# A change to a kernel

A Trainium2 kernel in Tile for eight cores. Each change is traced through the code before it is run; then its result is given, and at the end why.

## The inputs

From the reference program:

~~~python
kernel_name = 'mk_macaron_d1_jaxref_r4_137a34'
_drawn_inputs = setup_float32
def setup_float32(seed: int=0):
    np.random.seed(seed)
    _w = jnp.asarray
    def _L0_attn_setup():
        import jax, jax.numpy as jnp
        import numpy as np
        B, N, C = (4, 1370, 256)
        H, DH = (16, C // 16)
        N_ROPE = 1369
        def _rotate_half(x):
            x1, x2 = jnp.split(x, 2, axis=-1)
            return jnp.concatenate([-x2, x1], axis=-1)
        def _rope_apply(x, sin, cos):
            return x * cos + _rotate_half(x) * sin
        key = jax.random.key(0)
        ks = jax.random.split(key, 7)
        return {'x': jax.random.normal(ks[0], (B, N, C), dtype=jnp.float32), 'sin': jax.random.normal(ks[1], (N_ROPE, DH), dtype=jnp.float32), 'cos': jax.random.normal(ks[2], (N_ROPE, DH), dtype=jnp.float32), 'w_qkv': jax.random.normal(ks[3], (C, 3 * C), dtype=jnp.float32) * C ** (-0.5), 'b_qkv': jax.random.normal(ks[4], (3 * C,), dtype=jnp.float32) * 0.02, 'w_proj': jax.random.normal(ks[5], (C, C), dtype=jnp.float32) * C ** (-0.5), 'b_proj': jax.random.normal(ks[6], (C,), dtype=jnp.float32) * 0.02}
    _L0_attn_in = _L0_attn_setup()
    def _L0_ffn_setup():
        import jax, jax.numpy as jnp
        import numpy as np
        B, T, D, F_FF, E, TOP_K = (8, 512, 256, 1024, 8, 2)
        CAP_FACTOR = 1.25
        key = jax.random.key(0)
        ks = jax.random.split(key, 7)
        s = 0.02
        return {'x': jax.random.normal(ks[0], (B, T, D), dtype=jnp.float32), 'w_router': jax.random.normal(ks[1], (D, E), dtype=jnp.float32) * s, 'b_router': jnp.zeros((E,), dtype=jnp.float32), 'w1': jax.random.normal(ks[2], (E, D, F_FF), dtype=jnp.float32) * s, 'b1': jnp.zeros((E, F_FF), dtype=jnp.float32), 'w2': jax.random.normal(ks[3], (E, F_FF, D), dtype=jnp.float32) * s, 'b2': jnp.zeros((E, D), dtype=jnp.float32)}
    _L0_ffn_in = _L0_ffn_setup()
    _d = {'L0_attn_x': _L0_attn_in['x'], 'L0_attn_sin': _L0_attn_in['sin'], 'L0_attn_cos': _L0_attn_in['cos'], 'L0_attn_w_qkv': _L0_attn_in['w_qkv'], 'L0_attn_b_qkv': _L0_attn_in['b_qkv'], 'L0_attn_w_proj': _L0_attn_in['w_proj'], 'L0_attn_b_proj': _L0_attn_in['b_proj'], 'L0_ffn_w_router': _L0_ffn_in['w_router'], 'L0_ffn_b_router': _L0_ffn_in['b_router'], 'L0_ffn_w1': _L0_ffn_in['w1'], 'L0_ffn_b1': _L0_ffn_in['b1'], 'L0_ffn_w2': _L0_ffn_in['w2'], 'L0_ffn_b2': _L0_ffn_in['b2']}
    _x0 = _d['L0_attn_x']
    _d['L0_attn_x'] = jax.random.normal(jax.random.fold_in(jax.random.key(0), 1), (2, 2048, 256), dtype=_x0.dtype)
    del _x0
    return _d
def setup_float32(seed=0):
    import zlib
    import numpy as np
    out = dict(_drawn_inputs(seed))
    spreads = {'L0_ffn_b_router': (0.0, 0.1), 'L0_ffn_b1': (0.0, 0.318), 'L0_ffn_b2': (0.0, 0.1)}
    factors = {}
    for name, (base, spread) in spreads.items():
        noise = np.random.default_rng([zlib.crc32(name.encode()), seed]).standard_normal(out[name].shape)
        drawn = base * np.exp(spread * noise) if base else spread * noise
        out[name] = jnp.asarray(drawn.astype(out[name].dtype))
    for name, factor in factors.items():
        out[name] = (out[name] * factor).astype(out[name].dtype)
    return out
def setup_inputs():
    return {k: jnp.asarray(v).astype(jnp.bfloat16) for k, v in setup_float32(0).items()}
~~~

## The kernel

This version passes the check below. Parts that the changes do not touch are left out, as marked.

~~~python
import numpy as np
import ml_dtypes
import concourse.bass as bass
from concourse import mybir
from concourse.kernels.custom_comms.mesh import tile_mesh_allgather_device, tile_mesh_alltoall_device
from contextlib import nullcontext
from concourse.libnrt import PhysicalAddress, get_dma_mask_from_physical, logical_to_physical_core_id
BF = mybir.dt.bfloat16
F32 = mybir.dt.float32
U32 = mybir.dt.uint32
ALU = mybir.AluOpType
ACTF = mybir.ActivationFunctionType
AX = mybir.AxisListType
GROUPS = [list(range(8))]
CAP = 640
def input_shard_spec():
    return {}
NS = 112
SAFE = (75.0 * 4.0) ** 2
# ... lines 20 to 25 stand in the diff
    ustrict = (p[:, None] < p[None, :]).astype(np.float32)
    ones = np.ones((128, 128))
    perm = ((p[:, None] == p[None, :] + 16) & (p[None, :] % 32 < 16)).astype(np.float32)
    bsel = np.zeros((128, 8))
    for r in range(128):
        bsel[r, (r // 32) + (0 if r % 32 < 16 else 4)] = 1.0
    return np.concatenate([ident, ustrict, ones, perm, bsel], axis=1).astype(ml_dtypes.bfloat16)
def kernel(tc, ins, outs):
    nc = tc.nc
    x, out = ins["L0_attn_x"][:], outs[0][:]
    V, A, P, T, SP = nc.vector, nc.scalar, nc.gpsimd, nc.tensor, nc.sync
    pid = nc.sync.partition_id()
# ... lines 38 to 40 left out
    iota_d = nc.inline_tensor(np.repeat(np.arange(1.0, NS + 1), 8)[None, :].astype(ml_dtypes.bfloat16), name="ciota")
    pre_d = nc.inline_tensor(np.concatenate([np.ones((679, 16)), np.zeros((679, 16))], axis=1).astype(ml_dtypes.bfloat16), name="cpre")
    mk_d = nc.inline_tensor((np.arange(8)[None, :] < np.arange(8)[:, None]).astype(ml_dtypes.bfloat16), name="mkc")
    with (
        tc.sbuf_pool(name="w", bufs=1) as wp,
        tc.sbuf_pool(name="sb", bufs=1) as sb,
        tc.sbuf_pool(name="rot", bufs=2) as rp,
# ... lines 48 to 51 left out
        tc.manual_schedule(engines={ENG_PE, mybir.EngineType.SP}),
    ):
        def ps_big(dtype=F32):
            return big.tile([128, 1024], dtype, name="psb", tag="big")
        def ps_acc():
            return accp.tile([128, 512], F32, name="psa", tag="acc")
        xb = sb.tile([128, 4, 256], BF, name="xb")
        xv = x.rearrange("b n d -> (b n) d").rearrange("(i p c) d -> c p i d", c=8, p=128)
        SP.dma_start(out=xb[:], in_=xv[bass.ds(pid, 1)].squeeze(0))
        wrb = wp.tile([128, 2, 8], BF, name="wrb")
        A.dma_start(out=wrb[:], in_=ins["L0_ffn_w_router"][:].rearrange("(k p) e -> p k e", p=128))
        cb = wp.tile([128, 520], BF, name="cb")
        A.dma_start(out=cb[:], in_=cb_d[:, :])
        ident, ustrict, ones, perm = (cb[:, k * 128:(k + 1) * 128] for k in range(4))
        bsel = cb[:, 512:520]
        identf = wp.tile([128, 128], F32, name="identf")
        P.tensor_copy(out=identf[:], in_=ident)
        brt = wp.tile([128, 8], BF, name="brt")
        A.dma_start(out=brt[:], in_=ins["L0_ffn_b_router"][:].partition_broadcast(128))
        io8 = wp.tile([128, 42], F32, name="io8")
        A.dma_start(out=io8[:], in_=sm_d[:, :])
# ... lines 73 to 75 left out
        SP.dma_start(out=maskc[:], in_=mk_d[bass.ds(pid, 1), :].squeeze(0).partition_broadcast(128))
        iotaE = wp.tile([128, NS, 8], BF, name="iotaE")
        SP.dma_start(out=iotaE[:].rearrange("p s e -> p (s e)"), in_=iota_d[0, :].partition_broadcast(128))
# ... lines 79 to 82 left out
        def load_expert(e, gate=None):
            d = SP.dma_start(out=w1t[e], in_=ins["L0_ffn_w1"][e].rearrange("(k p) f -> p k f", p=128))
            if gate is not None:
                tc.add_manual_dep(d.ins, gate.ins.name, mybir.DependencyInfo(mybir.DependencyClass.Sync, mybir.DependencyReason.DATA), reason="weights behind the choice exchange")
            SP.dma_start(out=w2t[e], in_=ins["L0_ffn_w2"][e].rearrange("(c p) d -> p c d", p=128))
        b1r = wp.tile([64, 128], BF, name="b1r")
        b2t = wp.tile([128, 8, 256], BF, name="b2t")
        wqkv = wp.tile([128, 2, 768], BF, name="wqkv")
        bqkv = wp.tile([1, 768], BF, name="bqkv")
        bpt = wp.tile([1, 256], BF, name="bpt")
        wpj = wp.tile([128, 4, 256], BF, name="wpj")
        csd = dp.tile([2048, 32], BF, name="csd")
# ... lines 95 to 101 stand in the diff
            SP.dma_start(out=csd[0:679, :], in_=pre_d[:, :])
            SP.dma_start(out=csd[679:2048, 0:16], in_=ins["L0_attn_cos"][:, :])
            SP.dma_start(out=csd[679:2048, 16:32], in_=ins["L0_attn_sin"][:, :])
        def late_loads(gate):
            for e in range(1, 8):
                load_expert(e, gate)
                gate = None
# ... lines 109 to 111 left out
            SP.dma_start(out=csn[:], in_=csv[bass.ds(pid, 1)].squeeze(0))
            SP.dma_start(out=bpt[:], in_=ins["L0_attn_b_proj"][:].unsqueeze(0))
            wpv = ins["L0_attn_w_proj"][:].rearrange("(g h d) c -> h d g c", g=4, h=4)
            for h in range(4):
                SP.dma_start(out=wpj[32 * h:32 * h + 16, :, :], in_=wpv[h])
        mhalf = wp.tile([128, 4], F32, name="mhalf")
        P.memset(mhalf[:], -0.5)
# ... lines 119 to 125 stand in the diff
            w = ps_big()
            for _ in range(n):
                T.matmul(w[:, 0:512], lhsT=src[:, 0:128], rhs=src[:, 0:512], start=True, stop=True)
        pcs0 = ps_acc()
        for k in range(2):
            T.matmul(pcs0[:, 0:8], lhsT=ones, rhs=wrb[:, k, :], start=(k == 0), stop=(k == 1))
        wc = wp.tile([128, 2, 8], F32, name="wc")
        V.scalar_tensor_tensor(out=wc[:], in0=pcs0[:, 0:8].unsqueeze(1).to_broadcast([128, 2, 8]), scalar=-1.0 / 256, in1=wrb[:], op0=ALU.mult, op1=ALU.add)
        wch = wp.tile([128, 2, 8], BF, name="wch")
        V.tensor_copy(out=wch[:], in_=wc[:])
        wcl = wp.tile([128, 2, 8], BF, name="wcl")
        V.tensor_tensor(out=wcl[:], in0=wc[:], in1=wch[:], op=ALU.subtract)
        def stats(src, i, mv):
            st = rp.tile([128, 6], F32, name="st", tag="st")
            V.bn_stats(out=st[:], in_=src[:, i, :])
            V.bn_aggr(out=mv[:, i, :], in_=st[:])
        def rstd(mv, rs, sl):
            n = len(range(*sl.indices(4)))
            V.tensor_scalar(out=rs[:, sl], in0=mv[:, sl, 1], scalar1=1e-5, scalar2=None, op0=ALU.add)
            P.tensor_tensor(out=rs[:, sl], in0=rs[:, sl], in1=mhalf[:, 0:n], op=ALU.pow)
        class St:
            pass
        def alloc_state(nm):
            s = St()
            for n_, sh, dt_ in (("mv", [128, 4, 2], F32), ("rs", [128, 4], F32), ("lg", [128, 4, 8], F32), ("mx", [128, 4, 8], F32), ("ix", [128, 4, 8], U32),
                                ("ixf", [128, 4, 2], F32), ("m0", [128, 4, 8], BF), ("m1", [128, 4, 8], BF), ("mm", [128, 4, 8], BF),
# ... lines 152 to 166 stand in the diff
                    for k in range(2):
                        T.transpose(out=pt[:, (j * 2 + k) * 128:(j * 2 + k + 1) * 128], in_=src[:, i, k * 128:(k + 1) * 128], identity=ident)
                for q, cp in enumerate(cps):
                    cp(out=xt[:, q * n * 128:(q + 1) * n * 128], in_=pt[:, q * n * 128:(q + 1) * n * 128])
            for i in tl:
# ... lines 172 to 185 stand in the diff
            V.tensor_tensor(out=lg[:, sl, :], in0=lg[:, sl, :], in1=brt[:].unsqueeze(1).to_broadcast(sh), op=ALU.add)
            for i in tl:
                V.max(out=mx[:, i, :], in_=lg[:, i, :])
            for i in tl:
                V.max_index(out=ix[:, i, :], in_max=mx[:, i, :], in_values=lg[:, i, :])
            V.tensor_copy(out=s.ixf[:, sl, :], in_=ix[:, sl, 0:2])
            V.tensor_tensor(out=s.m0[:, sl, :], in0=iota8[:, 0:n, :], in1=s.ixf[:, sl, 0:1].to_broadcast(sh), op=ALU.is_equal)
            V.tensor_tensor(out=s.m1[:, sl, :], in0=iota8[:, 0:n, :], in1=s.ixf[:, sl, 1:2].to_broadcast(sh), op=ALU.is_equal)
            s.last = V.tensor_tensor(out=s.mm[:, sl, :], in0=s.m0[:, sl, :], in1=s.m1[:, sl, :], op=ALU.add)
        def side(s, src, tl, gate=None):
            n = len(tl)
            sl = slice(tl[0], tl[-1] + 1, tl[1] - tl[0])
            sh = [128, n, 8]
            def after(ins, what):
                if what is not None:
                    tc.add_manual_dep(ins.ins, what.ins.name, mybir.DependencyInfo(mybir.DependencyClass.NoSync, mybir.DependencyReason.DATA), reason="behind the critical chain")
            after(V.tensor_tensor(out=s.gt[:, sl, :], in0=s.lg[:, sl, :], in1=s.mx[:, sl, 0:1].to_broadcast(sh), op=ALU.subtract), s.last)
            for q, i in enumerate(tl):
                after(V.tensor_scalar(out=s.xn[:, i, :], in0=src[:, i, :], scalar1=s.mv[:, i, 0:1], scalar2=s.rs[:, i:i + 1], op0=ALU.subtract, op1=ALU.mult), s.last if q < 2 else gate)
            s.exp = A.activation(out=s.gt[:, sl, :], in_=s.gt[:, sl, :], func=ACTF.Exp)
            after(V.tensor_reduce(out=s.gs[:, sl], in_=s.gt[:, sl, :], axis=AX.X, op=ALU.add), gate)
            V.reciprocal(out=s.gs[:, sl], in_=s.gs[:, sl])
            V.tensor_tensor(out=s.gt[:, sl, :], in0=s.gt[:, sl, :], in1=s.gs[:, sl].unsqueeze(2).to_broadcast(sh), op=ALU.mult)
# ... lines 209 to 216 left out
        def experts(xn, wb, fin, cnt, slow, hooks={}):
# ... lines 218 to 230 left out
            ST = sb.tile([128, 4, 8, 128], BF, name="ST", tag="ST")
            def st_build(i):
                pst = accp.tile([128, 1024], BF, name="psst", tag="acc")
                for e in range(8):
                    T.transpose(out=pst[:, e * 128:(e + 1) * 128], in_=Sw[:, i, :, e], identity=ident)
                if i % 2 == 0:
                    V.tensor_copy(out=ST[:NS, i], in_=pst[:NS].rearrange("p (e t) -> p e t", e=8))
                else:
                    A.copy(out=ST[:NS, i], in_=pst[:NS].rearrange("p (e t) -> p e t", e=8))
            hsb, gl = {}, {}
            def w1_stage(e):
                h = ps_big()
                hv = h[:].rearrange("p (c s) -> p c s", s=128)
                hsb[e] = rp.tile([128, 8, NS], F32, name="hsb", tag="hsb")
                gl[e] = rp.tile([128, 8, NS], BF, name="gl", tag="gl")
                for c in range(8):
                    for k in range(2):
                        T.matmul(hv[:, c, 0:NS], lhsT=w1t[e][:, k, c * 128:(c + 1) * 128], rhs=bufT[k][(0, 0, 1, 1, 2, 2, 2, 2)[e]][:, (0, 1, 0, 1, 0, 1, 2, 3)[e], :], start=(k == 0), stop=(k == 1))
                for q in range(2):
                    V.tensor_tensor(out=hsb[e][:, 4 * q:4 * q + 4, :], in0=hv[:, 4 * q:4 * q + 4, 0:NS], in1=b1c[:, e * 8 + 4 * q:e * 8 + 4 * q + 4].unsqueeze(2).to_broadcast([128, 4, NS]), op=ALU.add)
                    last_gelu[0] = A.activation(out=gl[e][:, 4 * q:4 * q + 4, :], in_=hsb[e][:, 4 * q:4 * q + 4, :], func=ACTF.Gelu)
            w1_stage(0)
            w1_stage(1)
            st_build(0)
            st_build(1)
            y = []
            obs = {}
            def w2_stage(e):
# ... lines 259 to 269 stand in the diff
                if e == 1:
                    st_build(2)
                    st_build(3)
                if e in hooks:
# ... lines 274 to 286 stand in the diff
            kw_ = rp.tile([128, 4], BF, name="kw", tag="kw")
            V.tensor_copy(out=kw_[:], in_=wb[:, :, bass.ds(e, 1)].squeeze(2))
            w1s = SS[:, 1024:3072].rearrange("p (k f) -> p k f", k=2)
            V.tensor_copy(out=w1s, in_=w1all[:, bass.ds(e, 1)].squeeze(1))
            w2s = SS[:, 3072:5120].rearrange("p (c f) -> p c f", c=8)
            V.tensor_copy(out=w2s, in_=w2all[:, bass.ds(e, 1)].squeeze(1))
            b1s = sb.tile([128, 8], F32, name="b1s", tag="b1s")
            V.tensor_copy(out=b1s[:], in_=b1c[:].rearrange("p (e c) -> p e c", c=8)[:, bass.ds(e, 1)].squeeze(1))
            b2s = SS[:, 6912:7168]
            V.tensor_copy(out=b2s, in_=b2t[:, bass.ds(e, 1)].squeeze(1))
            Se = SS[:, 0:1024].rearrange("p (w i s) -> p w i s", w=2, i=4)
            V.memset(Se, 0.0)
            V.tensor_tensor(out=Se[:, 0, :, 0:NS], in0=iotaE[:, :, 0].unsqueeze(1).to_broadcast([128, 4, NS]), in1=ks[:].unsqueeze(2).to_broadcast([128, 4, NS]), op=ALU.is_equal)
            V.tensor_tensor(out=Se[:, 1, :, 0:NS], in0=Se[:, 0, :, 0:NS], in1=kw_[:].unsqueeze(2).to_broadcast([128, 4, NS]), op=ALU.mult)
# ... lines 301 to 303 left out
            be = SS[:, 6656:6912].rearrange("p (k s) -> p k s", k=2)
# ... lines 305 to 307 left out
            STe = SS[:, 6144:6656].rearrange("p (i t) -> p i t", i=4)
# ... lines 309 to 313 left out
            ge = SS[:, 5120:6144].rearrange("p (c s) -> p c s", c=8)
            for c in range(8):
                A.activation(out=ge[:, c, :], in_=hv[:, c, :], func=ACTF.Gelu, bias=b1s[:, c:c + 1])
            for c in range(8):
                T.matmul(pm[:, 0:256], lhsT=ge[:, c, :], rhs=w2s[:, c, :], start=(c == 0), stop=(c == 7))
            oe = rp.tile([128, 256], BF, name="oe", tag="oe")
            V.tensor_tensor(out=oe[:], in0=pm[:, 0:256], in1=b2s, op=ALU.add)
            for i in range(4):
                T.matmul(pm[:, i * 256:(i + 1) * 256], lhsT=STe[:, i, :], rhs=oe[:], start=True, stop=True)
            V.tensor_tensor(out=acc[:], in0=acc[:], in1=pm[:].rearrange("p (i d) -> p i d", i=4), op=ALU.add)
        def ffn(s, src, acc, fin, nm, last_tl, warm_src, after_recv=None, mid=lambda: None, wrap=nullcontext, finish=None, **kw):
            mm, gt, gs, xn = s.mm, s.gt, s.gs, s.xn
            mall = sb.tile([128, 8, 32], BF, name="mall", tag="mall")
            tile_mesh_allgather_device(tc, mall[:], mm[:].rearrange("p i e -> p (i e)"), "R p f -> S p R f", replica_groups=GROUPS)
            rhs2 = sb.tile([128, 4, 16], BF, name="rhs2", tag="rhs2")
            V.tensor_copy(out=rhs2[:, :, 8:16], in_=mm[:])
            warm(11, warm_src)
            with nc.allow_low_precision(reason="small integer counts, exact in bf16"):
                gate = V.tensor_reduce(out=rhs2[:, :, 0:8], in_=mall[:].rearrange("p c (i e) -> p i e c", e=8), axis=AX.X, op=ALU.add)
            side(s, src, last_tl, gate)
# ... lines 334 to 340 stand in the diff
            r2 = rhs2[:].rearrange("p i e -> p (i e)")
            T.matmul(pp[:, 0:64], lhsT=ustrict, rhs=r2, start=True, stop=False, skip_group_check=True)
            T.matmul(pp[:, 16:64], lhsT=ones, rhs=r2[:, 0:48], start=False, stop=False, skip_group_check=True)
            T.matmul(pp[:, 32:64], lhsT=ones, rhs=r2[:, 0:32], start=False, stop=False, skip_group_check=True)
            T.matmul(pp[:, 48:64], lhsT=ones, rhs=r2[:, 0:16], start=False, stop=False, skip_group_check=True)
            ppv = pp[:, 0:64].rearrange("p (i e) -> p i e", e=16)
            for c in range(8):
                T.matmul(ppv[:, :, 0:8], lhsT=ident, rhs=mym[:, c, :].rearrange("p (i e) -> p i e", e=8), start=False, stop=(c == 7), skip_group_check=True)
            kp = sb.tile([128, 4, 8], BF, name="kp", tag="kp")
            V.scalar_tensor_tensor(out=kp[:], in0=ppv[:, :, 0:8], scalar=CAP - 0.5, in1=mm[:], op0=ALU.is_lt, op1=ALU.mult)
            warm(3, warm_src)
            pcnt = ps_acc()
            for i in range(4):
                T.matmul(pcnt[:, 0:8], lhsT=ones, rhs=kp[:, i, :], start=(i == 0), stop=(i == 3))
            warm(2, warm_src)
            key = sb.tile([128, 4, 8], BF, name="key", tag="key")
            V.scalar_tensor_tensor(out=key[:], in0=ppv[:, :, 8:16], scalar=1.0, in1=kp[:], op0=ALU.add, op1=ALU.mult)
            keyf = sb.tile([128, 4, 8], F32, name="keyf", tag="keyf")
            build_s(key)
            V.scalar_tensor_tensor(out=keyf[:], in0=ppv[:, :, 8:16], scalar=1.0, in1=kp[:], op0=ALU.add, op1=ALU.mult)
            W = sb.tile([128, 4, 8], F32, name="W", tag="W")
            V.tensor_tensor(out=W[:], in0=gt[:], in1=kp[:], op=ALU.mult)
            V.tensor_reduce(out=gs[:], in_=W[:], axis=AX.X, op=ALU.add)
            V.tensor_scalar(out=gs[:], in0=gs[:], scalar1=1e-6, scalar2=None, op0=ALU.max)
            V.reciprocal(out=gs[:], in_=gs[:])
            wb = sb.tile([128, 4, 8], BF, name="wb", tag="wb")
            V.scalar_tensor_tensor(out=wb[:], in0=W[:], scalar=0.5, in1=gs[:].unsqueeze(2).to_broadcast([128, 4, 8]), op0=ALU.mult, op1=ALU.mult)
            def slow():
                with tc.If(ovf[0] > NS):
                    pm = ps_big()
                    with tc.For_i(0, 4):
                        V.tensor_scalar(out=keyf[:], in0=keyf[:], scalar1=float(-NS), scalar2=None, op0=ALU.add)
                        with tc.For_i(0, 8) as e:
                            one_expert(e, xn, keyf, wb, acc, pm)
                    P.memset(Sw[:, :, NS:128, :], 0.0)
            with wrap() as cc:
                experts(xn, wb, fin, pcnt[0:1, 0:8], slow, hooks={7: mid}, **kw)
                if finish:
                    finish(cc)
        last_gelu = [None]
        sa = alloc_state("a")
        x1 = sb.tile([128, 4, 256], F32, name="x1")
        xta = front_a(sa, xb, [0, 1, 2, 3], False, (A.copy, A.copy))
        front_b(sa, [0, 1, 2, 3], xta, False)
        b1c = wp.tile([128, 64], F32, name="b1c")
# ... lines 386 to 391 stand in the diff
        bqr = wp.tile([1, 4, 128], BF, name="bqr")
        csr = wp.tile([128, 2, 2, 8, 16], BF, name="csr")
        bcol = wp.tile([128, 8], F32, name="bcol")
        cst = wp.tile([128, 2, 256], BF, name="cst")
        def regroup(dst, dstr, src):
            for g in range(4):
                s = src.rearrange("p (q g h d) -> p g h q d", q=2, g=4, h=4)[:, g]
                d = dst[:, g].rearrange("p (h q d) -> p h q d", h=4, q=2)
# ... lines 400 to 403 left out
        def qkv_prep_pool(gate):
            late_loads(gate)
            A.copy(out=x1[:], in_=xb[:])
# ... lines 407 to 409 left out
            P.tensor_copy(out=csr[:], in_=csn[:].rearrange("p u (s d) -> p u s d", s=2).unsqueeze(3).to_broadcast([128, 2, 2, 8, 16]))
        def qkv_prep_pe():
            pbias = ps_big()
            for g in range(4):
                T.matmul(pbias[:, g:g + 1], lhsT=bqk[0:1, g, :], rhs=ones[0:1, 0:1], start=True, stop=True)
                T.matmul(pbias[:, 4 + g:5 + g], lhsT=bqr[0:1, g, :], rhs=ones[0:1, 0:1], start=True, stop=True)
# ... lines 416 to 418 left out
            A.copy(out=bcol[:], in_=pbias[:, 0:8])
            A.copy(out=cst[:], in_=pbias[:, 512:1024].rearrange("p (s j) -> p s j", s=2))
        mv1 = sb.tile([128, 4, 2], F32, name="mv1")
        rs1 = sb.tile([128, 4], F32, name="rs1")
        xn1 = sb.tile([128, 4, 256], BF, name="xn1", tag="hi")
        xnT = sb.tile([128, 2, 2, 256], BF, name="xnT", tag="lo")
        snd, rcv, kz, v1 = [], [], [], []
        for u in range(2):
            snd.append(sb.tile([128, 8, 192], BF, name=f"snd{u}"))
# ... lines 428 to 461 stand in the diff
                for k in range(2):
                    T.transpose(out=ptb[:, k * 256 + b * 128:k * 256 + (b + 1) * 128], in_=xn1[:, 2 * b + u, k * 128:(k + 1) * 128], identity=ident)
            (V.tensor_copy if u else A.copy)(out=xnT[:, u], in_=ptb[:, 0:512].rearrange("p (k t) -> p k t", k=2))
        def send_pair(u):
            tile_mesh_alltoall_device(tc, rcv[u][:], snd[u][:], replica_groups=GROUPS)
            P.tensor_copy(out=v1[u][:, :, :, 0:16], in_=rcv[u][:, :, 128:192].rearrange("p r (a d) -> p r a d", d=16))
        def v_part(u, b, hold={}):
            if b == 0:
                hold[u] = ps_acc()
            pv = hold[u]
            T.matmul(pv[:, b * 256:(b + 1) * 256], lhsT=ones[0:1, :], rhs=bqkv[0:1, 512:768], start=(b == 0), stop=False, skip_group_check=True)
            for k in range(2):
                T.matmul(pv[:, b * 256:(b + 1) * 256], lhsT=xnT[:, u, k, b * 128:(b + 1) * 128], rhs=wqkv[:, k, 512:768], start=False, stop=(k == 1), skip_group_check=True)
            if b == 1:
                (V.tensor_copy if u else A.copy)(out=snd[u][:].rearrange("p (b g) f -> p b g f", b=2)[:, :, :, 128:192], in_=pv[:].rearrange("p (b g d) -> p b g d", b=2, g=4))
        def qk_part(u, g):
            pq = ps_acc()
            for w_, o_ in ((wqk, 0), (wqr, 256)):
                for k in range(2):
                    T.matmul(pq[:, o_:o_ + 256], lhsT=w_[:, k, g, :], rhs=xnT[:, u, k, :], start=(k == 0), stop=(k == 1))
            qa = rp.tile([128, 2, 128], BF, name="qa1", tag="qa1")
            qr = rp.tile([128, 2, 128], BF, name="qr1", tag="qr1")
            for q, d_ in ((0, qa), (1, qr)):
                V.scalar_tensor_tensor(out=d_[:], in0=pq[:, q * 256:(q + 1) * 256].rearrange("p (b j) -> p b j", b=2), scalar=bcol[:, 4 * q + g:4 * q + g + 1], in1=cst[:, q:q + 1, u * 128:(u + 1) * 128].to_broadcast([128, 2, 128]), op0=ALU.add, op1=ALU.mult)
            P.tensor_tensor(out=snd[u][:].rearrange("p (b g) f -> p g b f", b=2)[:, g, :, 0:128], in0=qa[:], in1=qr[:], op=ALU.add)
        def qkv_pair(u):
            sv = snd[u][:].rearrange("p (b g) f -> p g b f", b=2)
            cv = [cst[:, w:w + 1, u * 128:(u + 1) * 128] for w in range(2)]
            for gp in range(2):
                pqa = ps_big()
                pqr = ps_big() if gp else [ps_acc(), ps_acc()]
                for gg in range(2):
# ... lines 494 to 496 left out
                    for w_, d_ in ((wqk, da), (wqr, dr)):
                        for k in range(2):
                            T.matmul(d_, lhsT=w_[:, k, g, :], rhs=xnT[:, u, k, :], start=(k == 0), stop=(k == 1))
                qa = rp.tile([128, 2, 2, 128], BF, name="qa", tag="qa")
                qr = rp.tile([128, 2, 2, 128], BF, name="qr", tag="qr")
                for gg in range(2):
                    g = gp * 2 + gg
                    dr = pqr[:, gg * 512:gg * 512 + 256] if gp else pqr[gg][:, 0:256]
                    A.activation(out=qa[:, gg], in_=pqa[:, gg * 512:gg * 512 + 256].rearrange("p (b j) -> p b j", b=2), func=ACTF.Identity, bias=bcol[:, g:g + 1])
                    V.scalar_tensor_tensor(out=qr[:, gg], in0=dr.rearrange("p (b j) -> p b j", b=2), scalar=bcol[:, 4 + g:5 + g], in1=cv[1].to_broadcast([128, 2, 128]), op0=ALU.add, op1=ALU.mult)
                V.tensor_tensor(out=qa[:].rearrange("p g b j -> p (g b) j"), in0=qa[:].rearrange("p g b j -> p (g b) j"), in1=cv[0].to_broadcast([128, 4, 128]), op=ALU.mult)
                V.tensor_tensor(out=sv[:, gp * 2:gp * 2 + 2, :, 0:128], in0=qa[:], in1=qr[:], op=ALU.add)
            for b in range(2):
                v_part(u, b)
            send_pair(u)
        def kz_part(u, a, b, cp, alloc=ps_acc):
            pk = alloc()
            n = (b - a) * 128
            T.matmul(pk[:, 0:n], lhsT=perm, rhs=rcv[u][:, a:b, 0:128], start=True, stop=True)
            cp(out=kz[u][:, a:b, :], in_=pk[:, 0:n].rearrange("p (r j) -> p r j", j=128))
# ... lines 517 to 523 stand in the diff
        tr_pair(1)
        qk_part(1, 0)
# ... lines 526 to 533 stand in the diff
        oaccs = {}
        oqs = [sb.tile([128, 16, 32], BF, name=f"oq{q}") for q in range(2)]
        for q in range(2):
            P.memset(oqs[q][:], 0.0)
        def qk_mm(scs, kcol, q):
            for h in range(4):
                T.matmul(scs[h // 2][:, (h % 2) * 512:(h % 2 + 1) * 512], lhsT=kcol[32 * h:32 * h + 32, :], rhs=q[32 * h:32 * h + 32], start=True, stop=True)
        def queries(qb):
            return rcv[qb // 2][:, :, (qb % 2) * 64:(qb % 2 + 1) * 64]
        def qk_stage(qb, kt):
            scs = [ps_big(), ps_big()]
            qk_mm(scs, kz[kt // 8][:, kt % 8, :], queries(qb))
            return scs
        def exp_stage(scs):
            pes = []
            for pr in range(2):
                pe = ppool.tile([128, 1024], BF, name="pe", tag="pe")
                A.activation(out=pe[:], in_=scs[pr][:], func=ACTF.Exp, scale=0.25)
                pes.append(pe)
            return pes
        sq = SS[:, 0:2048].rearrange("p (u r j) -> p u r j", u=2, r=8)
        nm = sb.tile([8, 5], F32, name="nm")
        def norm_chunk(c):
            pn = ps_acc()
# ... lines 558 to 571 left out
        def true_max(pes_last):
            pm, pa = ps_big(), ps_acc()
# ... lines 574 to 625 left out
        def pv_stage(qb, kt, pes):
# ... lines 627 to 629 left out
            for h in range(4):
                T.matmul(oaccs[qb][32 * h:32 * h + 32, :], lhsT=v1[u][:, r, h, :], rhs=pes[h // 2][:, (h % 2) * 512:(h % 2 + 1) * 512],
                         start=(kt == 0), stop=(kt == 15), skip_group_check=True)
        def normalise(qb):
            os_ = rp.tile([128, 16, 32], F32, name="os", tag="os")
            V.transpose(out=os_[:].rearrange("p a b -> p (a b)"), in_=oaccs[qb][:])
            rd = rp.tile([128, 16], F32, name="rd", tag="rd")
            V.reciprocal(out=rd[:], in_=os_[:, :, 16])
            oq = oqs[qb % 2]
            V.tensor_tensor(out=oq[:, :, 0:16], in0=os_[:, :, 0:16], in1=rd[:].unsqueeze(2).to_broadcast([128, 16, 16]), op=ALU.mult)
            on = rp.tile([128, 8, 64], BF, name="on", tag="on")
            V.transpose(out=on[:].rearrange("p r j -> p (r j)"), in_=oq[:].rearrange("p a b -> p (a b)"))
            tile_mesh_alltoall_device(tc, ro[:, :, qb * 64:(qb + 1) * 64], on[:], replica_groups=GROUPS)
        def proj_parts(u):
            parts = []
            for b in range(2):
                i, hold = 2 * b + u, {}
                def first(b=b, hold=hold):
                    hold["pj"] = ps_acc()
                    T.matmul(hold["pj"][:, 0:256], lhsT=ones[0:1, :], rhs=bpt[:], start=True, stop=False)
                def one(g, b=b, i=i, hold=hold):
                    T.matmul(hold["pj"][:, 0:256], lhsT=ro[:, b * 4 + g, u * 128:(u + 1) * 128], rhs=wpj[:, g, :], start=False, stop=(g == 3))
                    if g == 3:
                        V.tensor_tensor(out=x2[:, i, :], in0=x1[:, i, :], in1=hold["pj"][:, 0:256], op=ALU.add)
                parts += [first] + [lambda g=g, one=one: one(g) for g in range(4)]
# ... lines 655 to 675 stand in the diff
                pv_stage(*prev)
                if prev[1] == 15:
# ... lines 678 to 686 stand in the diff
                norm_chunk(kt - 8)
            if (qb, kt) == (0, 13):
# ... lines 689 to 703 stand in the diff
        xtd = front_a(sc_, x2, [1, 3], True, (A.copy, A.copy))
        front_b(sc_, [1, 3], xtd, True)
        oall = [sb.tile([128, 8, 256], BF, name=f"oall{i}", tag=("oall0", "oall1", "ro", "v1all")[i]) for i in range(4)]
        ov = out.rearrange("b n d -> (b n) d").rearrange("(i p c) d -> i p c d", c=8, p=128)
        order = (0, 2, 1, 3)
        lands = [oall[i][:, 1:8, :] for i in order]
        def send_out(cc):
            for arm in tc.SwitchCoreId([mybir.EngineType.Pool, mybir.EngineType.SP, mybir.EngineType.Activation], n=128):
# ... lines 712 to 725 stand in the diff
~~~

## The check

Each version is built for the chip and then run in the instruction-level simulator with its race detector on. The run must end, and the outputs must be finite and agree with the reference within bounds. A version can fail by a data race, a semaphore race, a deadlock, NaN or inf, wrong values, a read of memory that it has not written, or a refusal by the build. The simulator fills memory that was never written with NaN and refuses most reads of bytes that still belong to an earlier tile. Tile gives a tile its slot at its first write; tiles of one tag take their slots in the order in which the code first writes them, while other ready work may be reordered; a deadlock over slots is found when the kernel is built.

## Change 1, to the kernel above

~~~diff
--- before.py
+++ after.py
@@ -20,6 +20,9 @@
 ENG_PE = mybir.EngineType.PE
 def phys(logical):
     return PhysicalAddress.from_phys(logical_to_physical_core_id(logical))
+def mask_bits(src, dst):
+    mask = get_dma_mask_from_physical(src, dst)
+    return [b for b in range(16) if mask >> b & 1]
 def _consts():
     p = np.arange(128)
     ident = np.eye(128)
@@ -95,7 +98,9 @@
         csn = wp.tile([128, 2, 32], BF, name="csn")
         SP.dma_start(out=b1r[:], in_=ins["L0_ffn_b1"][:].rearrange("e (c f) -> (e c) f", c=8))
         load_expert(0)
-        SP.dma_start(out=b2t[:].rearrange("p e d -> p (e d)"), in_=ins["L0_ffn_b2"][:].rearrange("e d -> (e d)").partition_broadcast(128))
+        SS = sb.tile([128, 8192], BF, name="SS")
+        b2r = SS[0:1, 0:2048]
+        SP.dma_start(out=b2r, in_=ins["L0_ffn_b2"][:].rearrange("e d -> (e d)").unsqueeze(0))
         def qkv_loads():
             SP.dma_start(out=wqkv[:], in_=ins["L0_attn_w_qkv"][:].rearrange("(k p) f -> p k f", p=128))
             SP.dma_start(out=bqkv[:], in_=ins["L0_attn_b_qkv"][:].unsqueeze(0))
@@ -119,7 +124,6 @@
         P.memset(wpj[:], 0.0)
         v1all = sb.tile([128, 2, 8, 4, 32], BF, name="v1all", tag="v1all")
         P.memset(v1all[:], 1.0)
-        SS = sb.tile([128, 8192], BF, name="SS")
         S, Sw = (SS[:, o_:o_ + 4096].rearrange("p (i s e) -> p i s e", i=4, e=8) for o_ in (0, 4096))
         P.memset(Sw[:, :, NS:128, :], 0.0)
         def warm(n, src):
@@ -152,15 +156,23 @@
                                 ("gt", [128, 4, 8], F32), ("gs", [128, 4], F32), ("xn", [128, 4, 256], BF), ("lo", [128, 4, 256], BF), ("hi", [128, 4, 256], BF)):
                 setattr(s, n_, sb.tile(sh, dt_, name=n_ + nm, tag=n_))
             return s
+        def wide_parts(src, tl, xt, cps):
+            parts = []
+            for j, i in enumerate(tl):
+                def one(k, j=j, i=i, hold={}):
+                    if k == 0:
+                        hold[j] = ps_acc()
+                    T.transpose(out=hold[j][:, k * 128:(k + 1) * 128], in_=src[:, i, k * 128:(k + 1) * 128], identity=identf[:])
+                    if k == 1:
+                        cps[j](out=xt[:, j * 256:(j + 1) * 256], in_=hold[j][:, 0:256])
+                parts += [lambda one=one: one(0), lambda one=one: one(1)]
+            return parts
         def front_a(s, src, tl, wide, cps):
             n = len(tl)
             xt = sb.tile([128, n * 256], F32 if wide else BF, name="xt", tag=f"xt{n}")
             if wide:
-                for j, i in enumerate(tl):
-                    pt = ps_acc()
-                    for k in range(2):
-                        T.transpose(out=pt[:, k * 128:(k + 1) * 128], in_=src[:, i, k * 128:(k + 1) * 128], identity=identf[:])
-                    cps[j](out=xt[:, j * 256:(j + 1) * 256], in_=pt[:, 0:256])
+                for f_ in wide_parts(src, tl, xt, cps):
+                    f_()
             else:
                 pt = ps_big(BF)
                 for j, i in enumerate(tl):
@@ -172,14 +184,19 @@
                 stats(src, i, s.mv)
             rstd(s.mv, s.rs, slice(tl[0], tl[-1] + 1, tl[1] - tl[0]))
             return xt
-        def front_b(s, tl, xt, wide):
+        def logit_parts(n, xt, ws, pl):
+            seq = [(w_, k) for w_ in ws for k in range(2)]
+            def one(j, q):
+                w_, k = seq[q]
+                T.matmul(pl[:, j * 8:(j + 1) * 8], lhsT=xt[:, (j * 2 + k) * 128:(j * 2 + k + 1) * 128], rhs=w_[:, k, :], start=(q == 0), stop=(q == len(seq) - 1))
+            return [lambda j=j, q=q: one(j, q) for j in range(n) for q in range(len(seq))]
+        def front_b(s, tl, xt, wide, pl=None):
             n = len(tl)
             sl = slice(tl[0], tl[-1] + 1, tl[1] - tl[0])
-            pl = ps_acc()
-            seq = [(w_, k) for w_ in ((wc,) if wide else (wch, wcl)) for k in range(2)]
-            for j in range(n):
-                for q, (w_, k) in enumerate(seq):
-                    T.matmul(pl[:, j * 8:(j + 1) * 8], lhsT=xt[:, (j * 2 + k) * 128:(j * 2 + k + 1) * 128], rhs=w_[:, k, :], start=(q == 0), stop=(q == len(seq) - 1))
+            if pl is None:
+                pl = ps_acc()
+                for f_ in logit_parts(n, xt, (wc,) if wide else (wch, wcl), pl):
+                    f_()
             lg, mx, ix = s.lg, s.mx, s.ix
             sh = [128, n, 8]
             V.tensor_tensor(out=lg[:, sl, :], in0=pl[:, 0:8 * n].rearrange("p (i e) -> p i e", e=8), in1=s.rs[:, sl].unsqueeze(2).to_broadcast(sh), op=ALU.mult)
@@ -259,11 +276,11 @@
                 o = ps_big()
                 for c in range(8):
                     T.matmul(o[:NS, 0:256], lhsT=gl[e][:, c, :], rhs=w2t[e][:, c, :], start=(c == 0), stop=(c == 7))
-                obs[e] = rp.tile([128, 256], BF, name="ob", tag="ob")
+                obs[e] = snd[e // 6][:].rearrange("p r f -> p (r f)")[:, (e % 6) * 256:(e % 6 + 1) * 256]
                 V.tensor_tensor(out=obs[e][:NS], in0=o[:NS, 0:256], in1=b2t[:NS, e, :], op=ALU.add)
-            def comb(e):
-                for i in (0, 2, 1, 3):
-                    T.matmul(y[i % 2][:, (i // 2) * 256:(i // 2) * 256 + 256], lhsT=ST[:NS, i, e, :], rhs=obs[e][:NS], start=(e == 0 and i < 2), stop=(e == 7), skip_group_check=True)
+            def comb(e, hf):
+                for b in range(2):
+                    T.matmul(y[hf][:, b * 256:(b + 1) * 256], lhsT=ST[:NS, 2 * b + hf, e, :], rhs=obs[e][:NS], start=(e == 0 and b == 0), stop=(e == 7), skip_group_check=True)
             for e in range(8):
                 if e >= 1 and e + 1 < 8:
                     w1_stage(e + 1)
@@ -274,13 +291,19 @@
                     hooks[e]()
                 w2_stage(e)
                 if e == 1:
-                    y += [ps_acc(), ps_acc()]
+                    y.append(ps_acc())
                 if e:
-                    comb(e - 1)
+                    comb(e - 1, 0)
                 if e == 3:
                     slow()
-            comb(7)
-            fin(y)
+            y.append(ps_acc())
+            comb(0, 1)
+            comb(1, 1)
+            comb(7, 0)
+            fin(0, y[0])
+            for e in range(2, 8):
+                comb(e, 1)
+            fin(1, y[1])
         def one_expert(e, xn, keyf, wb, acc, pm):
             ks = rp.tile([128, 4], BF, name="ks", tag="ks")
             V.tensor_copy(out=ks[:], in_=keyf[:, :, bass.ds(e, 1)].squeeze(2))
@@ -334,7 +357,7 @@
             gl_ = A.preload_act_table(ACTF.Gelu)
             tc.add_manual_dep(gl_.ins, s.exp.ins.name, mybir.DependencyInfo(mybir.DependencyClass.NoSync, mybir.DependencyReason.DATA), reason="table switch after the gate exponentials")
             if after_recv:
-                after_recv(gate)
+                after_recv(s.last)
             mym = sb.tile([128, 8, 32], BF, name="mym", tag="mym")
             P.tensor_tensor(out=mym[:], in0=mall[:], in1=maskc[:].unsqueeze(2).to_broadcast([128, 8, 32]), op=ALU.mult)
             pp = ps_acc()
@@ -386,6 +409,13 @@
         pb1 = ps_big(BF)
         T.transpose(out=pb1[:, 0:64], in_=b1r[:], identity=ident[0:64, 0:64])
         V.tensor_copy(out=b1c[:], in_=pb1[:, 0:64])
+        b2f = b2t[:].rearrange("p e d -> p (e d)")
+        for q in range(2):
+            pb2 = ps_big()
+            for hf in range(2):
+                o_ = q * 1024 + hf * 512
+                T.matmul(pb2[:, hf * 512:(hf + 1) * 512], lhsT=ones[0:1, :], rhs=b2r[0:1, o_:o_ + 512], start=True, stop=True)
+            A.copy(out=b2f[:, q * 1024:(q + 1) * 1024], in_=pb2[:])
         wqk = wp.tile([128, 2, 4, 128], BF, name="wqk")
         wqr = wp.tile([128, 2, 4, 128], BF, name="wqr")
         bqk = wp.tile([1, 4, 128], BF, name="bqk")
@@ -428,34 +458,22 @@
             rcv.append(sb.tile([128, 8, 192], BF, name=f"rcv{u}"))
             kz.append(sb.tile([128, 8, 128], BF, name=f"kz{u}"))
             v1.append(v1all[:, u])
-        def fin_a(y):
-            def add(i):
-                V.tensor_tensor(out=x1[:, i, :], in0=x1[:, i, :], in1=y[i % 2][:, (i // 2) * 256:(i // 2) * 256 + 256], op=ALU.add)
-            def bn(i):
-                st = rp.tile([128, 6], F32, name="st", tag=f"st{i}")
-                V.bn_stats(out=st[:], in_=x1[:, i, :])
-                return st
-            def agg(u, sts):
+        def fin_a(u, y):
+            with tc.manual_schedule(engines={mybir.EngineType.DVE}):
+                sts = []
+                for i in (u, u + 2):
+                    V.tensor_tensor(out=x1[:, i, :], in0=x1[:, i, :], in1=y[:, (i // 2) * 256:(i // 2) * 256 + 256], op=ALU.add)
+                for i in (u, u + 2):
+                    sts.append(rp.tile([128, 6], F32, name="st", tag=f"st{i}"))
+                    V.bn_stats(out=sts[-1][:], in_=x1[:, i, :])
                 for i, st in zip((u, u + 2), sts):
                     V.bn_aggr(out=mv1[:, i, :], in_=st[:])
                 rstd(mv1, rs1, slice(u, 4, 2))
-            def norm(u):
                 for i in (u, u + 2):
                     V.tensor_scalar(out=xn1[:, i, :], in0=x1[:, i, :], scalar1=mv1[:, i, 0:1], scalar2=rs1[:, i:i + 1], op0=ALU.subtract, op1=ALU.mult)
-            with tc.manual_schedule(engines={mybir.EngineType.DVE}):
-                add(0)
-                add(2)
-                s0 = [bn(0), bn(2)]
-                agg(0, s0)
-                add(1)
-                add(3)
-                norm(0)
-                s1 = [bn(1), bn(3)]
-                agg(1, s1)
-                norm(1)
-        def fin_c(y):
-            for i in (0, 2, 1, 3):
-                V.tensor_tensor(out=oall[i][:, 0, :], in0=x2[:, i, :], in1=y[i % 2][:, (i // 2) * 256:(i // 2) * 256 + 256], op=ALU.add)
+        def fin_c(u, y):
+            for i in (u, u + 2):
+                V.tensor_tensor(out=oall[i][:, 0, :], in0=x2[:, i, :], in1=y[:, (i // 2) * 256:(i // 2) * 256 + 256], op=ALU.add)
         def tr_pair(u):
             ptb = ps_big(BF)
             for b in range(2):
@@ -517,7 +535,7 @@
         ffn(sa, xb, x1, fin_a, "a", [0, 1, 2, 3], xta, after_recv=qkv_prep_pool, mid=qkv_prep_pe)
         pl_ = A.preload_act_table_set("exp_and_others")
         tc.add_manual_dep(pl_.ins, last_gelu[0].ins.name, mybir.DependencyInfo(mybir.DependencyClass.Sync, mybir.DependencyReason.DATA), reason="table switch after the last gelu")
-        warm(10, xta)
+        warm(6, xta)
         tr_pair(0)
         warm(2, xta)
         qkv_pair(0)
@@ -526,8 +544,6 @@
         qk_part(1, 1)
         with tc.high_priority(offset=200):
             kz_part(0, 0, 2, A.copy, ps_big)
-            kz_part(0, 2, 5, V.tensor_copy, ps_big)
-            kz_part(0, 5, 8, V.tensor_copy)
         ro = sb.tile([128, 8, 256], BF, name="ro", tag="ro")
         x2 = sb.tile([128, 4, 256], F32, name="x2")
         sc_ = alloc_state("c")
@@ -655,21 +671,32 @@
             return parts
         steps = [(qb, kt) for qb in range(4) for kt in range(16)]
         fill = []
+        def nop():
+            pass
         def spare():
             if fill:
                 fill.pop(0)()
         def sq_part(u):
             P.tensor_tensor(out=sq[:, u], in0=rcv[u][:, :, 0:128], in1=rcv[u][:, :, 0:128], op=ALU.mult)
-        def early_front():
-            front_b(sc_, [0, 2], xtc[0], True)
+        def early_stats():
+            for i in (0, 2):
+                stats(x2, i, sc_.mv)
+            rstd(sc_.mv, sc_.rs, slice(0, 3, 2))
+        early = {}
+        def early_alloc():
+            early["pl"] = ps_acc()
+            early["parts"] = logit_parts(2, early["xt"], (wc,), early["pl"])
+        def early_choice():
+            front_b(sc_, [0, 2], early["xt"], True, early["pl"])
             side(sc_, x2, [0, 2])
-        xtc = []
         prev = None
         for (qb, kt) in steps:
             if (qb, kt) == (1, 0):
                 with tc.If(safe == 0):
                     true_max(prev[2])
             scs = qk_stage(qb, kt)
+            if (qb, kt) == (0, 0):
+                kz_part(0, 2, 5, V.tensor_copy)
             pes = exp_stage(scs)
             spare()
             if prev is not None:
@@ -678,9 +705,9 @@
                     normalise(prev[0])
             spare()
             if (qb, kt) == (0, 0):
-                fill += [lambda: qk_part(1, 2), lambda: None, lambda: qk_part(1, 3), lambda: None, lambda: v_part(1, 0), lambda: v_part(1, 1), lambda: send_pair(1)]
+                fill += [lambda: kz_part(0, 5, 8, V.tensor_copy), lambda: qk_part(1, 2), nop, lambda: qk_part(1, 3), nop, lambda: v_part(1, 0), nop, lambda: v_part(1, 1), lambda: send_pair(1)]
             if (qb, kt) == (0, 4):
-                fill += [lambda: kz_part(1, 0, 3, V.tensor_copy), lambda: None, lambda: kz_part(1, 3, 5, V.tensor_copy), lambda: None, lambda: kz_part(1, 5, 8, V.tensor_copy)]
+                fill += [lambda: kz_part(1, 0, 3, V.tensor_copy), nop, lambda: kz_part(1, 3, 5, V.tensor_copy), nop, lambda: kz_part(1, 5, 8, V.tensor_copy)]
                 sq_part(0)
                 sq_part(1)
             if qb == 0 and 8 <= kt < 12:
@@ -689,15 +716,19 @@
                 safe = norm_flag()
             if (qb, kt) == (2, 7):
                 pr = proj_parts(0)
-                fill += pr[:5] + [lambda: None, lambda: None] + pr[5:]
-            if (qb, kt) == (2, 14):
-                xtc.append(front_a(sc_, x2, [0, 2], True, (V.tensor_copy, V.tensor_copy)))
-            if (qb, kt) == (3, 2):
-                early_front()
+                fill += pr[:5] + [nop, nop] + pr[5:]
+            if (qb, kt) == (2, 13):
+                early["xt"] = sb.tile([128, 512], F32, name="xt", tag="xt2")
+                early_stats()
+                wpt = wide_parts(x2, [0, 2], early["xt"], (V.tensor_copy, V.tensor_copy))
+                fill += [wpt[0], wpt[1], nop, nop, wpt[2], wpt[3]]
+            if (qb, kt) == (3, 3):
+                early_alloc()
+                fill += [f for q_ in early["parts"] for f in (q_, nop)] + [early_choice]
             prev = (qb, kt, pes)
         pv_stage(*prev)
         normalise(3)
-        warm(7, xta)
+        warm(10, xta)
         for f_ in proj_parts(1):
             f_()
         warm(3, xta)
@@ -712,14 +743,18 @@
                 rank = arm.logical % 8
                 root = phys(arm.logical - rank)
                 if rank:
+                    bits = mask_bits(arm.pa.phys, root.phys)
                     for q, i in enumerate(order):
-                        cc.remote_dma(oall[i][:, rank, :], oall[i][:, 0, :], remote_sem=cc.sems[q + 4 * (rank // 4)], pid=root.pnc, routing_id=root.rid, dma_engine_mask=get_dma_mask_from_physical(arm.pa.phys, root.phys))
+                        cc.remote_dma(oall[i][:, rank, :], oall[i][:, 0, :], remote_sem=cc.sems[q + 4 * (rank // 4)], pid=root.pnc, routing_id=root.rid, dma_engine_mask=sum(1 << b for b in bits[q::4]))
                 else:
                     cc.wait_entry_barrier(synchronizes=lands)
+                    for q, i in enumerate(order):
+                        (SP if q % 2 == 0 else A).dma_start(out=ov[i][:, 0:1, :], in_=oall[i][:, 0:1, :])
                     for hf in range(2):
-                        got = sum(get_dma_mask_from_physical(phys(arm.logical + r).phys, root.phys).bit_count() for r in range(max(1, 4 * hf), 4 * hf + 4))
                         for q, i in enumerate(order):
-                            cc.wait_inc(cc.sems[q + 4 * hf], got, acquire=[oall[i][:, max(1, 4 * hf):4 * hf + 4, :]])
-                            (SP if q % 2 == 0 else A).dma_start(out=ov[i][:, 4 * hf:4 * hf + 4, :], in_=oall[i][:, 4 * hf:4 * hf + 4, :])
+                            lo, hi = max(1, 4 * hf), 4 * hf + 4
+                            got = sum(len(mask_bits(phys(arm.logical + r).phys, root.phys)[q::4]) for r in range(lo, hi))
+                            cc.wait_inc(cc.sems[q + 4 * hf], got, acquire=[oall[i][:, lo:hi, :]])
+                            (SP if q % 2 == 0 else A).dma_start(out=ov[i][:, lo:hi, :], in_=oall[i][:, lo:hi, :])
         ffn(sc_, x2, x2, fin_c, "c", [1, 3], xta, finish=send_out,
             wrap=lambda: tc.collective(replica_groups=GROUPS, shared_outs=lands, sems=8))
~~~

### Trace

1. The hunks in order.
   - `mask_bits` lists the bits of a DMA mask.
   - `b2t` is no longer broadcast by DMA. One row goes to `b2r = SS[0:1, 0:2048]`, and `SS` is allocated earlier.
   - `wide_parts` and `logit_parts` split `front_a` and `front_b` into callables.
   - `obs[e]` moves from tag `ob` into `snd[0]` and `snd[1]`.
   - `comb` takes a half; `y[1]` is allocated after the loop, and `fin` is called per half.
   - `after_recv` gets `s.last`.
   - `b2t` is now filled by K=1 matmuls into `ps_big`, then `A.copy`.
   - `fin_a` and `fin_c` are per half.
   - The warm counts change.
   - `kz_part(0,2,5)` moves to step (0,0) and `kz_part(0,5,8)` into `fill`. The fill lists grow and the early front is split.
   - The remote DMAs use a quarter of the mask bits each, and slot 0 is stored separately.

2. `b2r`: the DMA writes partition 0, elements 0 to 2047 of `SS`. The first matmul reads 0:512 and the last reads 1536:2048 (q=1, hf=1). `Sw` starts at 4096, so `P.memset(Sw[:, :, NS:128, :], 0.0)` does not touch the row. S covers 0:4096 and is built in `ffn`, later in the code, so Tile orders that overwrite behind the reads. Each output is 512 fp32, one bank, with `start=True`. Multiplying by `ones` is exact for bf16 values. `A.copy` reads 1024 fp32 and writes bf16 SBUF, legal for ScalarE. All 128 partitions of `b2t` are written before `b2t[:NS, e, :]` is read.

3. `obs` in `snd`: one `snd` row is 8*192 = 1536 elements. For e=0 the slice is 0:256 and for e=5 it is 1280:1536; e=6 and e=7 take 0:512 of `snd[1]`. Nothing overlaps, and `snd` is filled in the Python list before `ffn(sa, ...)` runs. In the first FFN the attention writes of `snd` come after the combs that read them. In the second FFN both sends have already been issued in program order, so the overwrite is a tracked dependency. This place holds.

4. PSUM of `y`: for each half, `start=(e == 0 and b == 0)` clears the bank bits, then b=1 finds its columns clear and overwrites. The PSUM page of the Trainium skill states this idiom for disjoint columns. Half 0 runs e=0..6 in the loop, then 7. Half 1 runs 0, 1, then 2..7. Each (e, half) occurs once, and `fin(0, y[0])` follows `comb(7, 0)`. `y[1]` is another tile, so `fin_a(0, ...)` reading `y[0]` does not meet the bank of half 1. The pool's slot count is among the left-out lines; fewer accumulators are held in the loop than before.

5. `after_recv(s.last)`: `late_loads` places its first weight load behind the choice instead of behind the exchange result. `s.last` is issued earlier, so no cycle arises from it.

6. Schedule of `kz`: step (0,0) calls `qk_stage` on `kz[0][:,0]`, which came from `kz_part(0,0,2)`. Then `kz_part(0,2,5)` is issued, before kt=2. `kz_part(0,5,8)` is the first fill item, popped at (0,1), before kt=5. Both are in time.

7. Question: does everything that follows the lengthened first fill list still come after its last item? Each step pops twice: once after `exp_stage`, once after `pv_stage`. The list is appended at the end of (0,0), after both pops.
   - Old list, 7 items: (0,1) `qk_part(1,2)`, empty; (0,2) `qk_part(1,3)`, empty; (0,3) `v_part(1,0)`, `v_part(1,1)`; (0,4) `send_pair(1)` on the first pop.
   - New list, 9 items: (0,1) `kz_part(0,5,8)`, `qk_part(1,2)`; (0,2) nop, `qk_part(1,3)`; (0,3) nop, `v_part(1,0)`; (0,4) nop, `v_part(1,1)`; (0,5) `send_pair(1)`.

8. At the end of (0,4) the code runs `sq_part(0)` and `sq_part(1)`, and that block's position is unchanged. `sq_part(1)` is `P.tensor_tensor(out=sq[:, 1], in0=rcv[1][:, :, 0:128], in1=rcv[1][:, :, 0:128], op=ALU.mult)`. The writer of `rcv[1]` is `tile_mesh_alltoall_device(tc, rcv[u][:], snd[u][:], ...)` inside `send_pair(1)`, now traced one step later. In the old order `send_pair(1)` was popped before the block; in the new order it follows.

9. Could another write of `rcv[1]` come earlier? The printed lines allocate it as `sb.tile([128, 8, 192], BF, name=f"rcv{u}")`, untagged, with no memset. The only printed write is the exchange. `obs` uses `snd`, not `rcv`. So Tile sees a read of a tile with no earlier writer. It can put no wait for the exchange on that read; it sees only a write after a read, which would even hold the exchange behind the squares. Tile gives a slot at first write, so the read names bytes that have never been written under that tile, on every schedule.

10. The rest of that list: `send_pair(1)` at (0,5), then `kz_part(1,0,3)`; (0,6) nop, `kz_part(1,3,5)`; (0,7) nop, `kz_part(1,5,8)`. `qk_stage(0, 8)` comes next, so `kz[1]` is in time.

11. `proj_parts(0)`: 12 items from (2,7) are popped in (2,8) to (2,13), the twelfth on the second pop of (2,13). `early_stats` follows it and finds `x2[:, 0]` and `x2[:, 2]` written. `wpt` is popped at (2,14), (2,15) as nops, and (3,0). `early_alloc` is at (3,3), after `early["xt"]` is full. The four matmuls and their gaps take eight pops, (3,4) to (3,7), and `early_choice` is popped at (3,8).

12. The output: `bits[q::4]` for q=0..3 divides the mask, and `got` counts the same lengths, so sender and receiver agree. Whether each mask has at least four bits is not printed. Slot 0 is stored by its own DMA, and `lo` is 1 for hf=0, so all eight slots are stored once.

13. Weighing: the one failure found is step 8, the read of `rcv[1]` by `sq_part(1)` ahead of the exchange that first writes it. It is fixed by trace order, so it does not depend on timing. It should be met in the first attention steps, or when the tile is resolved at the build. If the read runs, unwritten memory holds NaN, but the read itself is the first fault. The forecast is a failure by a read of never-written memory.

Verdict before the run: it reads memory that it has not written, or goes out of bounds (chance of passing: 4 in 100).

### Result

The version read memory that it had not written, or went out of bounds.

~~~text
concourse.bass_interp.WorkerFailure: Worker process crashed during simulation: 1 (exit code 1), 2 (exit code 1), 3 (exit code 1), 4 (exit code 1), 5 (exit code 1), 6 (exit code 1), 7 (exit code 1), 8 (exit code 1)
Worker 1 raised RuntimeError: Attempt to read data for sbuf tensor rcv1_263 (id: 63) accessed memory that's uninitialized
(The other workers' errors are in this exception's `raised`, and on stderr.)
~~~

## Trying a fix

Steps 8 and 9 found this fault: "rcv1_263" is `rcv[1]`, read by `sq_part(1)` at the end of (0,4), while `send_pair(1)` is popped at (0,5). The repair must trace the square after that exchange; moving only that call leaves the fill list as changed.

~~~diff
--- before.py
+++ after.py
@@ -710,4 +710,5 @@
                 fill += [lambda: kz_part(1, 0, 3, V.tensor_copy), nop, lambda: kz_part(1, 3, 5, V.tensor_copy), nop, lambda: kz_part(1, 5, 8, V.tensor_copy)]
                 sq_part(0)
+            if (qb, kt) == (0, 5):
                 sq_part(1)
             if qb == 0 and 8 <= kt < 12:
~~~

`send_pair(1)` is the first pop of (0,5), and the moved square runs at the end of that step, so Tile can order it behind the exchange. The first `norm_chunk` comes at (0,8), still later. No tile, slot or count is added. What could still fail was hidden by this fault: something that the run meets only after this read. The printed lines give no sign of one. Chance of passing: 84 in 100.

The patched version passed the check.

The run confirms that tracing `sq_part(1)` at the end of (0,5) removes the read ahead of the exchange; on a chip the patched version was not run. It is a cure and keeps the longer fill list. It gives up the call's place beside `sq_part(0)`, one step earlier. Dropping the nop before `lambda: v_part(1, 1)` would instead put `send_pair(1)` on the second pop of (0,4), at the cost of that gap.

## Why change 1 failed

The rule, from the code and the message: Tile derives dependencies in traced order, so a read traced before the first write of its tile gets no wait for that write. Before the change, the seven-item list protected `sq_part(1)`: its last item fell on the first pop of (0,4), ahead of the block.

A chip would be harmed too: by the code, the squares of `rcv[1]` would be taken from stale bytes. That they feed the `safe` flag is inferred, as the bodies of `norm_chunk` and `norm_flag` are not printed.

The trace in hindsight. The forecast was right. Steps 7 to 9 decided it: the pop-by-pop count, the unmoved block, and the search for an earlier writer of `rcv[1]`.

Step 6's placing of `kz_part(0,5,8)` at (0,1) and step 10's (0,5) to (0,7) hold, as does step 11's early choice at (3,8).

Step 4 left the accumulator pool's slot count to unprinted lines, and step 12 left open whether each mask has four bits. The failing run settles that the slots suffice: it reached the simulator, and a deadlock over slots is found when the kernel is built. The patched version keeps both places unchanged and passed, so neither fails this check. Step 13's hedge between a fault at the build and one in the run is settled: the error came during simulation.

To carry over. When items are added to a work list popped a fixed number per step, recount the step of each later item and compare it with every direct call, keyed to a fixed step, that reads what an item writes.
